# A change to a kernel

A Trainium2 kernel in Tile for eight cores. Each change is traced through the code before it is run; then its result is given, and at the end why.

## The inputs

From the reference program:

~~~python
kernel_name = 'mk_conv_preact_d2_conv_nhwc192_93ac73'
~~~

The reference program's inputs, by name, type and shape, before any split over the cores:

~~~text
x: bfloat16 [32, 56, 56, 192]
L0_conv_qkv_weight: bfloat16 [576, 192]
L0_conv_qkv_bias: bfloat16 [576]
L0_conv_proj_weight: bfloat16 [192, 192]
L0_conv_proj_bias: bfloat16 [192]
L0_conv_rel_bias_table: bfloat16 [169, 6]
L1_conv_Wv: bfloat16 [192, 192]
L1_conv_Wa: bfloat16 [192, 486]
L1_conv_ba: bfloat16 [486]
L1_conv_Wp: bfloat16 [192, 192]
L1_conv_bp: bfloat16 [192]
~~~

## The kernel

This version passes the check below. Parts that the changes do not touch are left out, as marked.

~~~python
from contextlib import nullcontext
import numpy as np
import ml_dtypes
import concourse.bass as bass
from concourse import mybir
from concourse.libnrt import PhysicalAddress
from concourse.replica_groups import get_dma_mask_from_physical
BF = mybir.dt.bfloat16
F32 = mybir.dt.float32
ALU = mybir.AluOpType
ACTF = mybir.ActivationFunctionType
AX = mybir.AxisListType
NIMG = 4
HW = 56
T = HW * HW
C = 192
SC = 32 ** -0.5
PIT = 60
PP = 58
def input_shard_spec():
    return {"x": (("core_a", "core_b", "hbm"), None, None, None)}
def _consts():
# ... lines 23 to 27 left out
    def g(a, b):
        same = (a[:, None] // 6 == b[None, :] // 6) & (a[:, None] >= 0) & (b[None, :] >= 0)
        return same.astype(np.float32) / 6.0
# ... lines 31 to 38 left out
    qq = (q >= 4).astype(int)
    def mask(row, col):
        reg = row * rr * 2 + col * qq
        return np.where(reg[:, None] != reg[None, :], -100.0, 0.0)
    def pair(a, b):
        out = np.zeros((128, 49), np.float32)
        out[0:49] = a
        out[64:113] = b
        return out
# ... lines 48 to 54 left out
    return c
def _ap(t, dims, off=0, p0=0):
    base = t.ap
    return bass.AP(t.tensor, t.offset + p0 * base[0][0] + off, dims)
def _compute(tc, ins, loc, nimg=NIMG, exchange=None):
    nc = tc.nc
    PE, DVE, ACT, POOL, SP = nc.tensor, nc.vector, nc.scalar, nc.gpsimd, nc.sync
    x = ins["x"].rearrange("b h w c -> b (h w) c")
    cs = {k: nc.inline_tensor(v, name="k_" + k) for k, v in _consts().items()}
    adram = nc.dram_tensor("adram", [nimg * 784, 1026], BF)
    with tc.sbuf_pool(name="res", bufs=1) as res, tc.sbuf_pool(name="w3", bufs=2) as w3:
        xT1 = res.tile([128, nimg, T], BF, name="xT1")
        xT2 = res.tile([128, nimg, T], BF, name="xT2")
        ident = res.tile([128, 128], BF, name="ident")
        gn = res.tile([128, 512], F32, name="gn")
        abd = [res.tile([128, 16, 756], BF, name=f"abd{i}") for i in range(2)]
        c0cm = tc.sbuf_pool(name="c0", bufs=1)
        c0 = c0cm.__enter__()
        wT1 = c0.tile([128, 576], BF, name="wT1")
        wT2 = c0.tile([128, 576], BF, name="wT2")
        pT1 = c0.tile([128, 192], BF, name="pT1")
        pT2 = c0.tile([128, 192], BF, name="pT2")
        pT1b = c0.tile([128, 128], BF, name="pT1b")
        pT2b = c0.tile([128, 128], BF, name="pT2b")
        sel = c0.tile([128, 98], BF, name="sel")
        msk = c0.tile([128, 245], BF, name="msk")
        tab1 = c0.tile([128, 6], BF, name="tab1")
        tab2 = c0.tile([128, 6], BF, name="tab2")
        bcol = c0.tile([128, 8], BF, name="bcol")
        wl = c0.tile([128, 486], BF, name="wl")
        wl2 = c0.tile([128, 486], BF, name="wl2")
        wa1 = res.tile([128, 486], BF, name="wa1")
        wa2 = res.tile([128, 486], BF, name="wa2")
        wv1 = res.tile([128, 192], BF, name="wv1")
        wv2 = res.tile([128, 192], BF, name="wv2")
        wp1 = res.tile([128, 192], BF, name="wp1")
        wp2 = res.tile([128, 192], BF, name="wp2")
        pbias = c0.tile([128, 2], F32, name="pbias")
        bias = res.tile([128, 6, 49], BF, name="bias")
        expB = res.tile([128, 6, 49], BF, name="expB")
        bqk = c0.tile([128, 4], F32, name="bqk")
# ... lines 96 to 98 left out
        def load_first():
# ... lines 100 to 116 left out
            ACT.dma_start(out=sel[:], in_=cs["sel"][:, :])
            def col(j, src, lo, n, p0=0):
                POOL.dma_start(out=bcol[p0:p0 + n, j:j + 1], in_=src[lo:lo + n].unsqueeze(1))
            for j in range(4):
                col(j, qb, 96 * j, 96)
# ... lines 122 to 142 left out
        def perms():
            def perm(dst, src, mul):
                DVE.tensor_scalar(out=dst.rearrange("p (q h) -> p q h", q=9),
                                  in0=src.rearrange("p (h q) -> p q h", q=9),
                                  scalar1=mul, scalar2=None, op0=ALU.mult)
            return [lambda: perm(wa1[:], wl[:], 0.25), lambda: perm(wa2[64:128], wl2[64:128], 0.25),
                    lambda: perm(wa2[0:1], wl2[0:1], 1.0)]
        pnames = {}
        def psp_name(psp):
            return pnames[id(psp)]
        def gn_pieces(stp, psp, src1, src2, res_, eps=1e-5, E=POOL):
            st = stp.tile([128, 2, 7, 6], F32, name="bnst")
            ag = stp.tile([128, 2, 2], F32, name="bnag")
            out, hold = [], []
            def s1(k):
                DVE.bn_stats(out=st[:, 0, k, :], in_=src1[:, 448 * k:448 * k + 448])
            def s2(k):
                DVE.bn_stats(out=st[64:128, 1, k, :], in_=src2[64:128, 448 * k:448 * k + 448])
            def both(k):
                s1(k)
                s2(k)
            if E is DVE:
                out += [lambda k=k, f=f: f(k) for f in (s1, s2) for k in range(7)]
            else:
                out += [lambda k=k: both(k) for k in range(7)]
            def final():
                DVE.memset(ag[0:64, 1, :], 0.0)
                DVE.bn_aggr(out=ag[:, 0, :], in_=st[:, 0])
                DVE.bn_aggr(out=ag[64:128, 1, :], in_=st[64:128, 1])
                m2 = stp.tile([128, 2, 1], F32, name="m2")
                DVE.tensor_tensor(out=m2[:], in0=ag[:, :, 0:1], in1=ag[:, :, 0:1], op=ALU.mult)
                DVE.tensor_tensor(out=ag[:, :, 1:2], in0=ag[:, :, 1:2], in1=m2[:], op=ALU.add)
                hold.append(m2)
            def final1():
                ps = psp.tile([128, 512], F32, name=psp_name(psp))
                PE.matmul(ps[:, 0:2], gn[:, 0:128], ag[:, 0, :], start=True, stop=False)
                PE.matmul(ps[:, 0:2], gn[:, 128:256], ag[:, 1, :], start=False, stop=True)
                PE.matmul(ps[:, 2:4], gn[:, 256:384], ag[:, 0, :], start=True, stop=False)
                PE.matmul(ps[:, 2:4], gn[:, 384:512], ag[:, 1, :], start=False, stop=True)
                hold.append(ps)
            def final2():
                m2, ps = hold
                mv = stp.tile([128, 2, 2], F32, name="mv")
                DVE.tensor_copy(mv[:].rearrange("p a b -> p (a b)"), ps[:, 0:4])
                sb = res_[0] if res_ else stp.tile([128, 2, 2], F32, name="sb")
                vr = stp.tile([128, 2, 1], F32, name="vr")
                mean, y = mv[:, :, 0:1], sb[:, :, 0:1]
                E.tensor_tensor(out=m2[:], in0=mean, in1=mean, op=ALU.mult)
                E.tensor_tensor(out=vr[:], in0=mv[:, :, 1:2], in1=m2[:], op=ALU.subtract)
                E.tensor_scalar(out=vr[:], in0=vr[:], scalar1=0.0, scalar2=eps, op0=ALU.max, op1=ALU.add)
                hold.extend([sb, vr, mean, y])
                if not res_:
                    res_.append(sb)
            def final3():
                m2, _, sb, vr, mean, y = hold
                I32 = mybir.dt.int32
                DVE.tensor_scalar(out=y.bitcast(I32), in0=vr[:].bitcast(I32), scalar1=1, scalar2=None,
                                  op0=ALU.logical_shift_right)
                DVE.tensor_scalar(out=y.bitcast(I32), in0=y.bitcast(I32), scalar1=-1, scalar2=0x5f3759df,
                                  op0=ALU.mult, op1=ALU.add)
                for _ in range(3):
                    E.tensor_tensor(out=m2[:], in0=y, in1=y, op=ALU.mult)
                    E.tensor_tensor(out=m2[:], in0=m2[:], in1=vr[:], op=ALU.mult)
                    E.tensor_scalar(out=m2[:], in0=m2[:], scalar1=-0.5, scalar2=1.5, op0=ALU.mult, op1=ALU.add)
                    E.tensor_tensor(out=y, in0=y, in1=m2[:], op=ALU.mult)
                E.tensor_tensor(out=m2[:], in0=mean, in1=y, op=ALU.mult)
                E.tensor_scalar(out=sb[:, :, 1:2], in0=m2[:], scalar1=-1.0, scalar2=None, op0=ALU.mult)
            out.append((final, final1, final2, final3))
            return out
        xp1s = [res.tile([128, 57, PP], BF, name=f"xp1_{i}") for i in range(2)]
        xp2s = [res.tile([128, 57, PP], BF, name=f"xp2_{i}") for i in range(2)]
        pl1s = [res.tile([128, 784], BF, name=f"pl1_{i}") for i in range(2)]
        pl2s = [res.tile([128, 784], BF, name=f"pl2_{i}") for i in range(2)]
        ptmp = res.tile([128, 14, 56], F32, name="ptmp")
        gn2 = {b: [res.tile([128, 2, 2], F32, name=f"gn2_{b}")] for b in range(nimg)}
        def prep_stats(b, psp):
            return gn_pieces(w3, psp, xT1[:, b, :], xT2[:, b, :], gn2[b])
        def prep_norm(b):
            xp1, xp2, pl1, pl2 = xp1s[b % 2], xp2s[b % 2], pl1s[b % 2], pl2s[b % 2]
            r = gn2[b]
            out = []
            def norm(j, h):
                sb, xp, xt = r[0], (xp1, xp2)[j], (xT1, xT2)[j]
                img = xt[:, b, :].rearrange("p (r c) -> p r c", r=56)[:, 28 * h:28 * h + 28]
                DVE.tensor_scalar(out=xp[:, 1 + 28 * h:29 + 28 * h, 2:58], in0=img, scalar1=sb[:, j, 0:1],
                                  scalar2=sb[:, j, 1:2], op0=ALU.mult, op1=ALU.add)
            def pool(j, h, step):
                xp, pl, sl = ((xp1, pl1, slice(0, 128)), (xp2, pl2, slice(64, 128)))[j]
                t = ptmp[sl]
                if step == 0:
                    POOL.tensor_tensor(out=t, in0=xp[sl, 1 + 28 * h:29 + 28 * h:2, 2:58],
                                       in1=xp[sl, 2 + 28 * h:29 + 28 * h:2, 2:58], op=ALU.add)
                    return
                POOL.tensor_tensor(out=pl[sl, 392 * h:392 * h + 392].rearrange("p (i j) -> p i j", i=14),
                                   in0=t[:, :, 0:56:2], in1=t[:, :, 1:56:2], op=ALU.add)
            for h in range(2):
                out += [[lambda j=j, h=h: norm(j, h)] + [lambda j=j, h=h, k=k: pool(j, h, k) for k in range(2)]
                        for j in range(2)]
            return out
        def weights(b, g, psp):
            pl1, pl2 = pl1s[b % 2], pl2s[b % 2]
            hold = []
            def first():
                L = psp.tile([128, 512], F32, name=psp_name(psp))
                hold.append(L)
                Lo = L[0:112, 0:486]
                PE.matmul(Lo, pl1[:, 112 * g:112 * g + 112], wa1[:], start=True, stop=False, skip_group_check=True)
                PE.matmul(Lo, pl2[:, 112 * g:112 * g + 112], wa2[:], start=False, stop=False, skip_group_check=True)
                nm = w3.tile([128, 54], BF, name="nm")
                hold.append(nm)
                DVE.tensor_reduce(out=nm[0:112], in_=Lo.rearrange("p (q h) -> p h q", q=9), axis=AX.X, op=ALU.max,
                                  negate=True)
            def second():
# ... lines 256 to 259 left out
                e = w3.tile([128, 486], BF, name="e")
                ACT.activation(e[0:112], Lo, ACTF.Exp, scale=SC)
                hold.append(e)
                s4 = w3.tile([128, 216], F32, name="s4")
                POOL.tensor_tensor(out=s4[0:112], in0=e[0:112, 0:216], in1=e[0:112, 216:432], op=ALU.add)
                POOL.tensor_tensor(out=s4[0:112, 0:108], in0=s4[0:112, 0:108], in1=s4[0:112, 108:216], op=ALU.add)
                rs = w3.tile([128, 54], F32, name="rs")
# ... lines 267 to 269 left out
            def third():
                e, rs = hold[2:]
                rb = w3.tile([128, 54], F32, name="rb")
                DVE.reciprocal(out=rb[0:112], in_=rs[0:112])
                an = w3.tile([128, 486], BF, name="an")
                DVE.tensor_tensor(out=an[0:112].rearrange("p (q h) -> p q h", q=9),
                                   in0=e[0:112].rearrange("p (q h) -> p q h", q=9),
                                   in1=_ap(rb[:], [[54, 112], [0, 9], [1, 54]]), op=ALU.mult)
                r0 = b * 784 + 112 * g
                SP.dma_start(out=bass.AP(adram[:, :].tensor, r0 * 1026, [[1026, 112], [108, 9], [1, 54]]),
                             in_=an[0:112].rearrange("p (q c) -> p q c", q=9))
            return first, second, third
        def weights_all(b, psp):
            return [weights(b, g, psp) for g in range(7)]
        def begin(f):
            if isinstance(f, tuple):
                f[0]()
                return list(f[1:])
            f()
            return []
        def run_all(fs):
            for f in fs:
                for g in begin(f):
                    g()
        As = {}
        def abd_load(b, g0, g1):
            k = 2 if g0 == 4 else (b + (g0 == 2)) % 2
            A = abd[k]
            nt = 8 * (g1 - g0)
            for n in range(0, 14, 2):
                off = (b * 784 + 112 * g0 + n) * 1026
                src = bass.AP(adram[:, :].tensor, off, [[108, 18], [14 * 1026, nt], [1, 108]])
                SP.dma_start(out=A[9 * n:9 * n + 18, 0:nt, 54 * n:54 * n + 108], in_=src)
            for g in range(g0, g1):
                As[(b, g)] = (A, 8 * (g - g0), (16, 16, 8)[k] * 756)
        NCH = nimg * 8
        zall = res.tile([128, NCH * 24], F32, name="zall")
        ENG = {mybir.EngineType.PE, mybir.EngineType.DVE, mybir.EngineType.Activation, mybir.EngineType.Pool}
        def layer0(safe):
# ... lines 309 to 315 left out
            ):
                NB = 2
                pnames[id(psO)] = "O"
                xns = [[a1.tile([128, T + 16], BF, name=f"xn{j}_{i}") for j in range(2)] for i in range(2)]
                qks = [a1.tile([96, 4, 408], BF, name=f"qk_{i}") for i in range(NB)]
                vts = [a1.tile([128, 4, 6, 33], BF, name=f"vt_{i}") for i in range(3)]
                Ps = [a1.tile([128, 1192], BF, name=f"P_{i}") for i in range(NB)]
                def gn_apply(b, E=POOL):
                    r = []
                    *stats, fin = gn_pieces(a2, psO, xT1[:, b, :], xT2[:, b, :], r, E=E)
                    xns_ = xns[b % 2]
                    ps_, is_ = T + 16, nimg * T
                    def norm(E, j, o, i):
                        sb = r[0]
                        if E is ACT:
                            ACT.activation(_ap(xns_[j][:], *o), _ap((xT1, xT2)[j][:, b, :], *i), ACTF.Identity,
                                           scale=sb[:, j, 0:1], bias=sb[:, j, 1:2])
                        else:
                            E.tensor_scalar(out=_ap(xns_[j][:], *o), in0=_ap((xT1, xT2)[j][:, b, :], *i),
                                            scalar1=sb[:, j, 0:1], scalar2=sb[:, j, 1:2], op0=ALU.mult, op1=ALU.add)
                    def wrap(Es):
                        for j in range(2):
                            norm(Es[j], j, ([[ps_, 128], [392, 7], [7, 7], [1, 4]], 343),
                                 ([[is_, 128], [392, 7], [56, 7], [1, 4]], 56 * 3 + 52))
                            norm(Es[j], j, ([[ps_, 128], [392, 7], [7, 7], [1, 3]], 343 + 4),
                                 ([[is_, 128], [392, 7], [56, 7], [1, 3]], 56 * 3))
                    def row(wi, Es):
                        for j in range(2):
                            for (ra, rb, u) in ([(0, 7, 7 * wi + 3)] if wi < 7 else [(0, 4, 52), (4, 7, 0)]):
                                n = rb - ra
                                norm(Es[j], j, ([[ps_, 128], [7, n], [49, 7], [1, 7]], 392 * wi + 7 * ra),
                                     ([[is_, 128], [56, n], [7, 7], [1, 7]], 56 * u + 3))
                                if wi == 7:
                                    norm(Es[j], j, ([[ps_, 128], [7, n], [1, 4]], 392 * wi + 343 + 7 * ra),
                                         ([[is_, 128], [56, n], [1, 4]], 56 * u + 52))
                                    norm(Es[j], j, ([[ps_, 128], [7, n], [1, 3]], 392 * wi + 343 + 7 * ra + 4),
                                         ([[is_, 128], [56, n], [1, 3]], 56 * u))
                    return stats, fin, wrap, [lambda Es=(ACT, POOL), wi=wi: row(wi, Es) for wi in range(8)]
# ... lines 354 to 362 left out
                if not safe:
# ... lines 364 to 375 left out
                    bps = psM.tile([128, 512], F32, name="mm")
# ... lines 377 to 379 left out
                    pps = psM.tile([128, 512], F32, name="mm")
# ... lines 381 to 383 left out
                    PE.matmul(pps[:, 1:2], pT2b[:], bcol[:, 5:6], start=False, stop=True)
                    def setup():
                        bview = bps[0:49, 0:294].rearrange("p (n a j) -> p j a n", a=2, j=3)
                        for p0 in (0, 64):
                            DVE.tensor_copy(bias[p0:p0 + 49].rearrange("p (j a) n -> p j a n", a=2), bview)
                        DVE.tensor_tensor(out=pbias[:], in0=pps[:, 0:2], in1=bcol[:, 6:8], op=ALU.add)
                        ACT.activation(expB[:], bias[:], ACTF.Exp)
                else:
                    for b in range(nimg):
                        for t in range(28):
                            xr = a2.tile([128, 192], BF, name="xr")
                            SP.dma_start(out=xr[0:112], in_=x[b, 112 * t:112 * t + 112, :])
                            for j, xt in enumerate((xT1, xT2)):
                                ps = psM.tile([128, 512], F32, name="mm")
                                PE.matmul(ps[:, 0:112], xr[0:112, 64 * j:64 * j + 128], ident[0:112, 0:112], start=True, stop=True)
                                DVE.tensor_copy(xt[:, b, 112 * t:112 * t + 112], ps[:, 0:112])
                    biasT = a1.tile([128, 6, 49], BF, name="biasT")
                    DVE.memset(biasT[:], 0.0)
                    ps = psM.tile([128, 512], F32, name="mm")
                    for p0 in (0, 64):
                        for h in range(6):
                            PE.matmul(ps[p0:p0 + 49, 49 * h:49 * h + 49], bias[p0:p0 + 49, h, :],
                                      ident[p0:p0 + 49, p0:p0 + 49], start=True, stop=True)
                        DVE.tensor_copy(biasT[p0:p0 + 49], ps[p0:p0 + 49, 0:294].rearrange("p (h n) -> p h n", h=6))
                    for f in gn0[0] + list(gn0[1]):
                        f()
                    def setup():
                        pass
                def front_qk(ch, js):
                    b, wi = divmod(ch, 8)
                    xn1, xn2 = xns[b % 2]
                    r1 = xn1[:, 392 * wi:392 * wi + 392]
                    r2 = xn2[:, 392 * wi:392 * wi + 392]
                    qk = qks[ch % NB]
                    for j in js:
                        ps = psM.tile([128, 512], F32, name="mm")
                        PE.matmul(ps[0:96, 0:392], wT1[:, 96 * j:96 * j + 96], r1, start=True, stop=False)
                        PE.matmul(ps[0:96, 0:392], wT2[:, 96 * j:96 * j + 96], r2, start=False, stop=True)
                        ACT.activation(qk[:, j, 0:392], ps[0:96, 0:392], ACTF.Identity, bias=bqk[0:96, j:j + 1],
                                       scale=SC if j < 2 else 1.0)
                def front(ch):
                    for hp in range(2):
                        front_qk(ch, (2 * hp, 2 * hp + 1))
                        front_v(ch, hp)
                def front_v(ch, hp):
                    b, wi = divmod(ch, 8)
                    xn1, xn2 = xns[b % 2]
                    vt = vts[ch % 3]
                    ps = psM.tile([128, 512], F32, name="mm")
                    for k in range(2):
                        for par in range(2):
                            o = ps[64 * par:64 * par + 64, 192 * k:192 * k + 192]
                            w0 = 392 * wi + 49 * (4 * hp + 2 * k + par)
                            PE.matmul(o, xn1[:, w0:w0 + 64], wT1[:, 384:576], start=True, stop=False, skip_group_check=True)
                            PE.matmul(o, xn2[:, w0:w0 + 64], wT2[:, 384:576], start=False, stop=True, skip_group_check=True)
                    DVE.tensor_copy(vt[:, 2 * hp:2 * hp + 2, :, 0:32],
                                    ps[:, 0:384].rearrange("p (k h e) -> p k h e", k=2, h=6))
                def qk_mms(S, ch, a, c, bia, extra=None):
                    wi = ch % 8
                    qk = qks[ch % NB]
                    first = True
                    for j in range(3):
                        st = True
                        if bia is not None:
                            PE.matmul(S[:, j, 0:392], ident[:], _ap(bia[:], [[294, 128], [49, 2], [0, 4], [1, 49]], 98 * j),
                                      start=True, stop=False, skip_group_check=True)
                            st = False
                        if wi == 7:
                            PE.matmul(S[:, j, 0:392], ident[:], _ap(msk[:], [[245, 128], [0, 2], [1, 196]]),
                                      start=st, stop=False, skip_group_check=True)
                        else:
                            o = S[:, j, 0:392].rearrange("p (a e) -> p a e", a=2)[:, :, 147:196]
                            PE.matmul(o, ident[:], _ap(msk[:], [[245, 128], [0, 2], [1, 49]], 196),
                                      start=st, stop=False, skip_group_check=True)
                    for pr in range(4):
                        for hh in range(2):
# ... lines 460 to 476 left out
                def scores(ch):
                    P = Ps[ch % NB]
                    mx = None
                    if safe:
                        S = psA.tile([128, 3, 512], F32, name="S")
                        qk_mms(S, ch, 0, 2, biasT)
                        mx = a2.tile([128, 24], BF, name="mx")
                        DVE.tensor_reduce(out=mx[:].rearrange("p (j e) -> p j e", j=3),
                                          in_=S[:, :, 0:392].rearrange("p j (e n) -> p j e n", n=49),
                                          axis=AX.X, op=ALU.max, negate=True)
                    S = psA.tile([128, 3, 512], F32, name="S")
                    qk_mms(S, ch, 2, 0, bias if safe else None, mx)
                    ACT.activation(P[:, 0:1176].rearrange("p (j e) -> p j e", j=3), S[:, :, 0:392], ACTF.Exp)
                    if not safe:
                        pv = P[:, 0:1176].rearrange("p (h k n) -> p h k n", h=6, k=4)
                        POOL.tensor_tensor(out=pv, in0=pv, in1=_ap(expB[:], [[294, 128], [49, 6], [0, 4], [1, 49]]), op=ALU.mult)
                ons, ots = {}, {}
                def av(ch):
                    P, vt = Ps[ch % NB], vts[ch % 3]
                    on = a2.tile([128, 4, 192], BF, name="on")
                    for hc in range(2):
                        O = psO.tile([128, 512], F32, name="O")
                        for k in range(2):
                            pr = 2 * hc + k
                            for h in range(6):
                                hh, r = divmod(h, 3)
                                for par in range(2):
                                    sl = slice(64 * par, 64 * par + 49)
                                    p0 = (r * 2 + hh) * 196 + pr * 49
                                    PE.matmul(O[64 * par:64 * par + 64, 198 * k + 33 * h:198 * k + 33 * h + 33],
                                              P[sl, p0:p0 + 64], vt[sl, pr, h, :], start=True, stop=True, skip_group_check=True)
                        Ov = O[:, 0:396].rearrange("p (e c) -> p e c", c=33)
                        z0 = 24 * ch + 12 * hc
                        DVE.reciprocal(out=zall[:, z0:z0 + 12], in_=Ov[:, :, 32])
                        DVE.tensor_tensor(out=on[:, 2 * hc:2 * hc + 2, :].rearrange("p k (h e) -> p (k h) e", h=6),
                                          in0=Ov[:, :, 0:32], in1=_ap(zall[:], [[NCH * 24, 128], [1, 12], [0, 32]], z0), op=ALU.mult)
                    ons[ch] = on
                def transp(ch):
                    on = ons.pop(ch)
                    ot = []
                    for j in range(2):
                        ps = psM.tile([128, 512], F32, name="mm")
                        for pr in range(4):
                            PE.matmul(ps[:, 98 * pr:98 * pr + 98], on[:, pr, 64 * j:64 * j + 128], sel[:], start=True, stop=True)
                        o = a2.tile([128, 392], BF, name=f"o{j}")
                        ACT.activation(o[:], ps[:, 0:392], ACTF.Copy)
                        ot.append(o)
                    ots[ch] = ot
                def proj(ch):
                    b, wi = divmod(ch, 8)
                    ot = ots.pop(ch)
                    v1, v2 = (o[:].rearrange("p (w r c) -> p r w c", w=8, r=7) for o in ot)
                    for (l1, l2, dst, sl, j) in ((pT1[:, 0:128], pT2[:, 0:128], xT1, slice(0, 128), 0),
                                                 (pT1b[:], pT2b[:], xT2, slice(64, 128), 1)):
                        ps = psM.tile([128, 512], F32, name="mm")
                        po = ps[:, 0:392]
                        PE.matmul(po, l1, v1, start=True, stop=False)
                        PE.matmul(po, l2, v2, start=False, stop=True)
                        pv = po.rearrange("p (r c) -> p r c", r=7)
                        img = dst[sl, b, :].rearrange("p (r c) -> p r c", r=56)
                        rows = [(0, 7, 7 * wi + 3)] if wi < 7 else [(0, 4, 52), (4, 7, 0)]
                        for (ra, rb, u) in rows:
                            for (ca, cb, uc) in ((0, 53, 3), (53, 56, 0)):
                                d = img[:, u:u + rb - ra, uc:uc + cb - ca]
                                DVE.scalar_tensor_tensor(out=d, in0=pv[sl, ra:rb, ca:cb], scalar=pbias[sl, j:j + 1],
                                                         in1=d, op0=ALU.add, op1=ALU.add)
                plan, after = {}, {}
                def put(ch, f, *later):
                    plan.setdefault(ch, []).append(f)
                    for d, g in later:
                        after.setdefault(ch + d, []).append(g)
                def put_stats(chs, stats, fin):
                    for ch, f in zip(chs, stats):
                        put(ch, f)
                    put(chs[-1], fin[0], (1, fin[1]), (1, fin[2]), (2, fin[3]))
                for wi in range(3, 8):
                    put(wi - 3, gn0[3][wi])
                for b, chs in zip(range(1, nimg), ((0, 0, 1, 1, 2, 2, 3), (4, 5, 6, 7, 8, 9, 10), (12, 13, 14, 15, 16, 17, 18))):
                    stats, fin, wrap, rows_ = gn_apply(b)
                    put_stats(chs, stats, fin)
                    put(8 * b - 3, lambda wrap=wrap: wrap((ACT, POOL)))
                    for wi in range(8):
                        put(8 * b - 3 + wi, rows_[wi])
                last = []
                if not safe:
                    clear = clears()
                    for k in range(len(clear)):
                        put(k, clear[k])
                    for k, f in enumerate(perms()):
                        put((11, 12, 15)[k], f)
                    put(17, prefill)
                    if nimg == NIMG:
                        *stats, fin = prep_stats(0, psO)
                        put_stats((9, 10, 11, 12, 13, 14, 15), stats, fin)
                        pools = []
                        for ch, (f, p0, p1) in zip((17, 18, 18, 19), prep_norm(0)):
                            put(ch, f)
                            pools += [p0, p1]
                        for k, f in enumerate(pools):
                            put(18 + k - (k > 6), f)
                        *stats, fin = prep_stats(1, psO)
                        put_stats((19, 20, 20, 21, 22, 24, 26), stats, fin)
                        for ch, (f, g, h) in zip((22, 23, 24, 25, 26, 27, 28), weights_all(0, psO)):
                            put(ch, f, (1, g), (2, h))
                        put(28, lambda: abd_load(0, 0, 2))
                        put(30, lambda: abd_load(0, 2, 4))
                if safe or nimg != NIMG:
                    last = prep_stats(0, psO) + [tuple(t) for t in prep_norm(0)] + prep_stats(1 % nimg, psO) + weights_all(0, psO)
                    last += [lambda: abd_load(0, 0, 2), lambda: abd_load(0, 2, 4)]
                gn0[3][0]()
                gn0[2]((DVE, DVE))
                gn0[3][1]()
                front(0)
                gn0[3][2]()
                setup()
                for ch in range(NCH + 1):
                    for f in after.get(ch, []):
                        f()
                    if ch < NCH:
                        scores(ch)
                    if ch > 0:
                        av(ch - 1)
                    if ch == NCH - 1 and not safe:
                        ranges(0, 24 * ch - 24)
                    if ch == NCH and not safe:
                        ranges(1, 24 * ch)
                        flags(psO)
                    if ch + 1 < NCH:
                        front(ch + 1)
                    if ch > 0:
                        transp(ch - 1)
                    work = plan.get(ch, [])
                    for f in work[:1]:
                        f()
                    if ch > 0:
                        proj(ch - 1)
                    for f in work[1:]:
                        f()
                run_all(last)
        def clears():
            def pads():
                for t in xp1s + xp2s:
                    POOL.memset(t[:, 0, :], 0.0)
                    POOL.memset(t[:, :, 0:2], 0.0)
            out = [pads]
            for t in pl2s:
                def f(t=t):
                    POOL.memset(t[0:64, :], 0.0)
                    POOL.memset(t[0:1, :], 1.0)
                out.append(f)
            az = [a[:].rearrange("p a b -> p (a b)").bitcast(F32) for a in abd[:2]]
            return out + [lambda a=a, k=k: POOL.memset(a[:, 864 * k:864 * k + 864], 0.0) for a in az for k in range(7)]
        def prefill():
            for b in range(nimg):
                for k in range(2):
                    SP.dma_start(out=adram[784 * b + 392 * k:784 * b + 392 * k + 392, :].flatten().rearrange("(p f) -> p f", p=112),
                                 in_=abd[k][0:112].rearrange("p a b -> p (a b)")[:, 0:3591])
        fr = res.tile([128, 6], F32, name="fr")
        fk = res.tile([128, 6], F32, name="fk")
        flag = res.tile([1, 1], mybir.dt.int32, name="flag")
        fone = res.tile([128, 1], F32, name="fone")
        fsum = res.tile([128, 1], F32, name="fsum")
        def ranges(k, hi, lo=[0]):
            z = zall[:, lo[0] if k else 0:hi]
            lo[0] = hi
            DVE.tensor_reduce(out=fr[:, 2 * k:2 * k + 1], in_=z, axis=AX.X, op=ALU.max)
            DVE.tensor_reduce(out=fr[:, 2 * k + 1:2 * k + 2], in_=z, axis=AX.X, op=ALU.min)
            if k == 0:
                DVE.memset(fone[:], 1.0)
                DVE.tensor_reduce(out=fr[:, 4:5], in_=bias[:], axis=AX.XY, op=ALU.max)
                DVE.tensor_reduce(out=fr[:, 5:6], in_=bias[:], axis=AX.XY, op=ALU.min)
        def flags(psp):
            for j, (lim, op) in enumerate(((1e30, ALU.is_le), (1e-30, ALU.is_ge)) * 2 + ((40.0, ALU.is_le), (-40.0, ALU.is_ge))):
                DVE.tensor_scalar(out=fk[:, j:j + 1], in0=fr[:, j:j + 1], scalar1=lim, scalar2=None, op0=op)
            DVE.tensor_reduce(out=fsum[:], in_=fk[:], axis=AX.X, op=ALU.add)
            fp = psp.tile([128, 512], F32, name="O")
            PE.matmul(fp[0:1, 0:1], fsum[:], fone[:], start=True, stop=True)
            DVE.tensor_scalar(out=flag[:], in0=fp[0:1, 0:1], scalar1=767.5, scalar2=None, op0=ALU.is_lt)
# ... lines 655 to 668 left out
        ):
            pnames[id(psN)] = "mm"
            abd.append(b1.tile([128, 8, 756], BF, name="abd2"))
            for k in range(4):
                POOL.memset(abd[2][:].rearrange("p a b -> p (a b)").bitcast(F32)[:, 756 * k:756 * k + 756], 0.0)
            ys2s = [b1.tile([128, 448], BF, name=f"ys2_{i}") for i in range(2)]
# ... lines 675 to 678 left out
            land = [b1.tile([128, 7, 768], BF, name=f"land{i}") for i in range(3)]
            sends = []
            def deliver(b, g, ob):
                if exchange is None:
                    SP.dma_start(out=loc[b][448 * g:448 * g + 448, :].rearrange("(p a) c -> p (a c)", a=4), in_=ob)
                else:
                    sends.append((b, g, ob))
            def im2col(b, i):
                xp1, xp2 = xp1s[b % 2], xp2s[b % 2]
                xc = b3.tile([128, 2, 252], BF, name="xc")
                d = [[57 * PP, 128], [2, 28], [PP, 3], [1, 3]]
                DVE.tensor_copy(_ap(xc[:], [[504, 128], [9, 28], [3, 3], [1, 3]]), _ap(xp1[:], d, 2 * i * PP + 1))
                DVE.tensor_copy(_ap(xc[:], [[504, 128], [9, 28], [3, 3], [1, 3]], 252), _ap(xp2[:], d, 2 * i * PP + 1))
                xcs[(b, i)] = xc
            def values(b, i):
                xc = xcs.pop((b, i))
                vp = psN.tile([128, 512], F32, name="mm")
                for half in range(2):
                    o = vp[0:126, 192 * half:192 * half + 192]
                    PE.matmul(o, xc[:, 0, 126 * half:126 * half + 126], wv1[:], start=True, stop=False)
                    PE.matmul(o, xc[:, 1, 126 * half:126 * half + 126], wv2[:], start=False, stop=True)
                vs = b3.tile([128, 2, 192], BF, name="vs")
                ACT.activation(vs[0:126].rearrange("p a c -> p (a c)"), vp[0:126, 0:384], ACTF.Copy)
                vss[(b, i)] = vs
            def aggregate(b, i):
# ... lines 704 to 706 left out
                if ii == 0:
                    Y[(b, g)] = (psY.tile([128, 512], F32, name="Y0"), psY.tile([128, 512], F32, name="Y1"), set())
# ... lines 709 to 731 left out
            def fold_out(b, g):
                Y0, Y1, _ = Y.pop((b, g))
                ys1 = b2.tile([128, 448], BF, name="ys1")
                ys2 = ys2s[g % 2]
                ACT.activation(ys1[:], Y0[:, 0:448], ACTF.Copy)
                ACT.activation(ys2[64:128], Y1[64:128, 0:448], ACTF.Copy)
                ob = b4.tile([128, 4, 192], BF, name="ob")
                yss[(b, g)] = (ys1, ys2, ob)
            def project(b, g, k):
                ys1, ys2, ob = yss[(b, g)]
                ps = psN.tile([128, 512], F32, name="mm")
                for u in range(2):
                    a = 2 * k + u
                    p0, p1 = 448 * g + a, 448 * g + 448
                    o = ps[0:112, 192 * u:192 * u + 192]
                    PE.matmul(ps[0:112, 192 * u:192 * u + 128], xT1[:, b, p0:p1:4], ident[:], start=u == 0,
                              stop=False, skip_group_check=True)
                    PE.matmul(ps[0:112, 192 * u + 128:192 * u + 192], xT2[:, b, p0:p1:4],
                              ident[:, 64:128], start=False, stop=False, skip_group_check=True)
                    PE.matmul(o, ys1[:, a::4], wp1[:], start=False, stop=False, skip_group_check=True)
                    PE.matmul(o, ys2[:, a::4], wp2[:], start=False, stop=True, skip_group_check=True)
                ACT.activation(ob[0:112, 2 * k:2 * k + 2].rearrange("p a c -> p (a c)"), ps[0:112, 0:384], ACTF.Copy)
                if k == 1:
                    yss.pop((b, g))
                    deliver(b, g, ob[0:112].rearrange("p a c -> p (a c)"))
            opened = []
            def open_exchange():
                if exchange is not None:
                    e = len(opened)
                    opened.append(exchange(e // 7, e % 7, land[e % 3][0:112]))
            def send_exchange():
                if sends and exchange is not None:
                    b, g, ob = sends.pop(0)
                    opened[7 * b + g](ob)
            rows = [(b, i) for b in range(nimg) for i in range(28)]
            with tc.manual_schedule(engines=ENG | {mybir.EngineType.SP}):
                im2col(*rows[0])
                im2col(*rows[1])
                values(*rows[0])
                tail, late = [], {}
                for t, (b, i) in enumerate(rows):
                    g, ii = divmod(i, 4)
                    if i == 0:
                        todo = {}
                        if b + 1 < nimg:
                            for k, (f, p0, p1) in enumerate(prep_norm(b + 1)):
                                todo[k] = (f, ((2 + k, p0), (3 + k, p1)))
                            for k, (f, h, l) in enumerate(weights_all(b + 1, psN)):
                                todo[11 + 2 * k - k // 6] = (f, ((1, h), (4, l)))
                        if b + 2 < nimg:
                            *st, fin = prep_stats(b + 2, psN)
                            for k, f in enumerate(st):
                                todo[(4, 5, 6, 7, 8, 9, 10)[k]] = (f, ())
                            todo[12] = (fin[0], tuple((1 + j, f) for j, f in enumerate(fin[1:])))
                    if i == 0 and b:
                        abd_load(b, 2, 4)
                    if i == 2:
                        abd_load(b, 4, 5)
                    if i == 9:
                        abd_load(b, 5, 7)
                    if i == 24 and b + 1 < nimg:
                        abd_load(b + 1, 0, 2)
                    if ii == 0:
                        send_exchange()
                    if t >= 6 and ii == 2:
                        open_exchange()
                    if t + 2 < len(rows):
                        im2col(*rows[t + 2])
                    if t + 1 < len(rows):
                        values(*rows[t + 1])
                    if tail and ii >= 2:
                        tail.pop(0)()
                    for f in late.pop(t, []):
                        f()
                    if i in todo:
                        f, later = todo[i]
                        f()
                        for d, h in later:
                            late.setdefault(t + d, []).append(h)
                    aggregate(b, i)
                    if ii == 0 and t > 0:
                        bp, ip = rows[t - 1]
                        fold_out(bp, ip // 4)
                        tail = [lambda k=k, bp=bp, ip=ip: project(bp, ip // 4, k) for k in range(2)]
                for k in sorted(late):
                    for f in late[k]:
                        f()
                fold_out(nimg - 1, 6)
                project(nimg - 1, 6, 0)
                send_exchange()
                open_exchange()
                project(nimg - 1, 6, 1)
                send_exchange()
def kernel(tc, ins, outs):
    nc = tc.nc
    out = outs[0].rearrange("b h w c -> b (h w) c")
    def route(phys, node_id, logical):
        home = logical - logical % 8
        chip = [PhysicalAddress.from_phys(phys // 8 * 8 + p, node_id=node_id) for p in range(8)]
        (pa,) = [c for c in chip if c.to_logical() == home]
        return {"pid": pa.pnc, "routing_id": pa.rid, "dma_engine_mask": get_dma_mask_from_physical(phys, pa.phys)}
    def arrivals(arm):
        chip = [PhysicalAddress.from_phys(arm.pa.phys // 8 * 8 + p, node_id=arm.pa.node_id) for p in range(8)]
        return sum(bin(route(c.phys, c.node_id, c.to_logical())["dma_engine_mask"]).count("1")
                   for c in chip if c.to_logical() != arm.logical)
    def exchange(b, g, land):
        p0, n = 448 * g * C, 768
        block = tc.collective(replica_groups=[list(range(8))], shared_outs=[land], sems=1, alternate_barrier_sems=True)
        cc = block.__enter__()
# ... lines 841 to 856 left out
~~~

## The check

Each version is built for the chip and then run in the instruction-level simulator with its race detector on. The run must end, and the outputs must be finite and agree with the reference within bounds. A version can fail by a data race, a semaphore race, a deadlock, NaN or inf, wrong values, a read of memory that it has not written, or a refusal by the build. The simulator fills memory that was never written with NaN and refuses most reads of bytes that still belong to an earlier tile. Tile gives a tile its slot at its first write; tiles of one tag take their slots in the order in which the code first writes them, while other ready work may be reordered; a deadlock over slots is found when the kernel is built.

## Change 1, to the kernel above

~~~diff
--- before.py
+++ after.py
@@ -150,7 +150,7 @@
         pnames = {}
         def psp_name(psp):
             return pnames[id(psp)]
-        def gn_pieces(stp, psp, src1, src2, res_, eps=1e-5, E=POOL):
+        def gn_pieces(stp, psp, src1, src2, res_, eps=1e-5, E=POOL, halves=True):
             st = stp.tile([128, 2, 7, 6], F32, name="bnst")
             ag = stp.tile([128, 2, 2], F32, name="bnag")
             out, hold = [], []
@@ -163,6 +163,8 @@
                 s2(k)
             if E is DVE:
                 out += [lambda k=k, f=f: f(k) for f in (s1, s2) for k in range(7)]
+            elif halves:
+                out += [lambda k=k, f=f: f(k) for k in range(7) for f in (s1, s2)]
             else:
                 out += [lambda k=k: both(k) for k in range(7)]
             def final():
@@ -215,8 +217,8 @@
         pl2s = [res.tile([128, 784], BF, name=f"pl2_{i}") for i in range(2)]
         ptmp = res.tile([128, 14, 56], F32, name="ptmp")
         gn2 = {b: [res.tile([128, 2, 2], F32, name=f"gn2_{b}")] for b in range(nimg)}
-        def prep_stats(b, psp):
-            return gn_pieces(w3, psp, xT1[:, b, :], xT2[:, b, :], gn2[b])
+        def prep_stats(b, psp, halves=False):
+            return gn_pieces(w3, psp, xT1[:, b, :], xT2[:, b, :], gn2[b], halves=halves)
         def prep_norm(b):
             xp1, xp2, pl1, pl2 = xp1s[b % 2], xp2s[b % 2], pl1s[b % 2], pl2s[b % 2]
             r = gn2[b]
@@ -421,10 +423,6 @@
                         PE.matmul(ps[0:96, 0:392], wT2[:, 96 * j:96 * j + 96], r2, start=False, stop=True)
                         ACT.activation(qk[:, j, 0:392], ps[0:96, 0:392], ACTF.Identity, bias=bqk[0:96, j:j + 1],
                                        scale=SC if j < 2 else 1.0)
-                def front(ch):
-                    for hp in range(2):
-                        front_qk(ch, (2 * hp, 2 * hp + 1))
-                        front_v(ch, hp)
                 def front_v(ch, hp):
                     b, wi = divmod(ch, 8)
                     xn1, xn2 = xns[b % 2]
@@ -540,58 +538,70 @@
                                 d = img[:, u:u + rb - ra, uc:uc + cb - ca]
                                 DVE.scalar_tensor_tensor(out=d, in0=pv[sl, ra:rb, ca:cb], scalar=pbias[sl, j:j + 1],
                                                          in1=d, op0=ALU.add, op1=ALU.add)
-                plan, after = {}, {}
-                def put(ch, f, *later):
-                    plan.setdefault(ch, []).append(f)
-                    for d, g in later:
-                        after.setdefault(ch + d, []).append(g)
-                def put_stats(chs, stats, fin):
-                    for ch, f in zip(chs, stats):
-                        put(ch, f)
-                    put(chs[-1], fin[0], (1, fin[1]), (1, fin[2]), (2, fin[3]))
+                plan = {}
+                def put(ch, slot, f):
+                    plan.setdefault((ch, slot), []).append(f)
+                def work(ch, slot):
+                    for f in plan.pop((ch, slot), []):
+                        f()
+                def put_stats(slots, stats, fin):
+                    for (ch, slot), f in zip(slots, stats):
+                        put(ch, slot, f)
+                    ch = slots[-1][0] + (slots[-1][1] == "B")
+                    put(ch, "A", fin[0])
+                    put(ch + 1, "M", fin[1])
+                    put(ch + 1, "A", fin[2])
+                    put(ch + 2, "S", fin[3])
+                AAB = lambda *chs: [(ch, k) for ch in chs for k in "AAB"]
                 for wi in range(3, 8):
-                    put(wi - 3, gn0[3][wi])
-                for b, chs in zip(range(1, nimg), ((0, 0, 1, 1, 2, 2, 3), (4, 5, 6, 7, 8, 9, 10), (12, 13, 14, 15, 16, 17, 18))):
+                    put(wi - 3, "B", gn0[3][wi])
+                where = {1: [(-1, "B")] * 6 + AAB(0, 1) + [(2, "A")] * 2, 2: AAB(3, 4, 5, 6) + [(7, "A")] * 2,
+                         3: AAB(8, 14) + [(15, "B"), (16, "B")] + AAB(17) + [(18, "A")] * 3}
+                for b in range(1, nimg):
                     stats, fin, wrap, rows_ = gn_apply(b)
-                    put_stats(chs, stats, fin)
-                    put(8 * b - 3, lambda wrap=wrap: wrap((ACT, POOL)))
-                    for wi in range(8):
-                        put(8 * b - 3 + wi, rows_[wi])
+                    put_stats(where[b], stats, fin)
+                    put(8 * b - 4, "B", rows_[0])
+                    put(8 * b - 3, "B", lambda wrap=wrap: wrap((ACT, POOL)))
+                    for wi in range(1, 8):
+                        put(8 * b - 4 + wi, "B", rows_[wi])
                 last = []
-                if not safe:
-                    clear = clears()
-                    for k in range(len(clear)):
-                        put(k, clear[k])
+                if safe:
+                    last = prep_stats(0, psO) + [tuple(t) for t in prep_norm(0)] + weights_all(0, psO)
+                    last += [lambda: abd_load(0, 0, 2), lambda: abd_load(0, 2, 4)]
+                else:
+                    for k, f in enumerate(clears()):
+                        put((0, 0, 1, 1, 2, 2, 3, 3, 6, 6, 7, 7, 8, 8, 9, 9, 10)[k], "B", f)
                     for k, f in enumerate(perms()):
-                        put((11, 12, 15)[k], f)
-                    put(17, prefill)
-                    if nimg == NIMG:
-                        *stats, fin = prep_stats(0, psO)
-                        put_stats((9, 10, 11, 12, 13, 14, 15), stats, fin)
-                        pools = []
-                        for ch, (f, p0, p1) in zip((17, 18, 18, 19), prep_norm(0)):
-                            put(ch, f)
-                            pools += [p0, p1]
-                        for k, f in enumerate(pools):
-                            put(18 + k - (k > 6), f)
-                        *stats, fin = prep_stats(1, psO)
-                        put_stats((19, 20, 20, 21, 22, 24, 26), stats, fin)
-                        for ch, (f, g, h) in zip((22, 23, 24, 25, 26, 27, 28), weights_all(0, psO)):
-                            put(ch, f, (1, g), (2, h))
-                        put(28, lambda: abd_load(0, 0, 2))
-                        put(30, lambda: abd_load(0, 2, 4))
-                if safe or nimg != NIMG:
-                    last = prep_stats(0, psO) + [tuple(t) for t in prep_norm(0)] + prep_stats(1 % nimg, psO) + weights_all(0, psO)
-                    last += [lambda: abd_load(0, 0, 2), lambda: abd_load(0, 2, 4)]
+                        put(19 + k, "A", f)
+                    put(12, "B", prefill)
+                    *stats, fin = prep_stats(0, psO, True)
+                    put_stats(AAB(9, 10, 11, 12) + [(13, "A")] * 2, stats, fin)
+                    pools = []
+                    for ch, (f, p0, p1) in zip((15, 15, 16, 16), prep_norm(0)):
+                        put(ch, "A", f)
+                        pools += [p0, p1]
+                    for ch, f in zip((15, 16, 17, 18, 19, 20, 22, 23), pools):
+                        put(ch, "B", f)
+                    for ch, fs in zip((22, 23, 24, 25, 26, 27, 28), weights_all(0, psO)):
+                        for c, k, f in zip((ch, ch, ch + 1), "MNA", fs):
+                            put(c, k, f)
+                    put(26, "B", lambda: abd_load(0, 0, 2))
+                    put(28, "B", lambda: abd_load(0, 2, 4))
+                def qkv(ch, js, hp):
+                    if ch < NCH:
+                        front_qk(ch, js)
+                        if hp is not None:
+                            front_v(ch, hp)
                 gn0[3][0]()
                 gn0[2]((DVE, DVE))
                 gn0[3][1]()
-                front(0)
+                qkv(0, (0, 1), 0)
+                qkv(0, (2, 3), 1)
+                setup()
                 gn0[3][2]()
-                setup()
+                work(-1, "B")
                 for ch in range(NCH + 1):
-                    for f in after.get(ch, []):
-                        f()
+                    work(ch, "S")
                     if ch < NCH:
                         scores(ch)
                     if ch > 0:
@@ -601,17 +611,19 @@
                     if ch == NCH and not safe:
                         ranges(1, 24 * ch)
                         flags(psO)
-                    if ch + 1 < NCH:
-                        front(ch + 1)
+                    qkv(ch + 1, (0, 1), 0)
+                    work(ch, "M")
+                    qkv(ch + 1, (2, 3), None)
+                    work(ch, "N")
                     if ch > 0:
                         transp(ch - 1)
-                    work = plan.get(ch, [])
-                    for f in work[:1]:
-                        f()
+                    work(ch, "A")
+                    if ch + 1 < NCH:
+                        front_v(ch + 1, 1)
                     if ch > 0:
                         proj(ch - 1)
-                    for f in work[1:]:
-                        f()
+                    work(ch, "B")
+                assert not plan
                 run_all(last)
         def clears():
             def pads():
@@ -773,16 +785,25 @@
                     g, ii = divmod(i, 4)
                     if i == 0:
                         todo = {}
+                        def at(row, f, *later):
+                            todo.setdefault(row, []).append((f, later))
+                        def at_stats(rows_, n):
+                            *st, fin = prep_stats(n, psN)
+                            for k, f in zip(rows_, st):
+                                at(k, f)
+                            at(rows_[-1] + 1, fin[0], *((1 + j, f) for j, f in enumerate(fin[1:])))
                         if b + 1 < nimg:
+                            r0 = 6 if b == 0 else 0
                             for k, (f, p0, p1) in enumerate(prep_norm(b + 1)):
-                                todo[k] = (f, ((2 + k, p0), (3 + k, p1)))
+                                at(r0 + k, f, (2 + k, p0), (3 + k, p1))
+                            r0 = 14 if b == 0 else 11
                             for k, (f, h, l) in enumerate(weights_all(b + 1, psN)):
-                                todo[11 + 2 * k - k // 6] = (f, ((1, h), (4, l)))
-                        if b + 2 < nimg:
-                            *st, fin = prep_stats(b + 2, psN)
-                            for k, f in enumerate(st):
-                                todo[(4, 5, 6, 7, 8, 9, 10)[k]] = (f, ())
-                            todo[12] = (fin[0], tuple((1 + j, f) for j, f in enumerate(fin[1:])))
+                                at(r0 + 2 * k - k // 6, f, (1, h), (4, l))
+                        if b == 0:
+                            at_stats((0, 0, 1, 1, 2, 2, 3), 1)
+                            at_stats((9, 10, 11, 13, 15, 17, 19), 2)
+                        elif b + 2 < nimg:
+                            at_stats((4, 5, 6, 7, 8, 9, 10), b + 2)
                     if i == 0 and b:
                         abd_load(b, 2, 4)
                     if i == 2:
@@ -803,8 +824,7 @@
                         tail.pop(0)()
                     for f in late.pop(t, []):
                         f()
-                    if i in todo:
-                        f, later = todo[i]
+                    for f, later in todo.get(i, []):
                         f()
                         for d, h in later:
                             late.setdefault(t + d, []).append(h)
~~~

### Trace

**Step 1. Hunks in order.**
- `gn_pieces` gains `halves`. With `E=POOL, halves=True` it returns 14 pieces (s1, s2 alternating); otherwise 7 `both` pieces. It touches `bnst`.
- `prep_stats` gains `halves=False`.
- `front` is removed.
- The layer-0 plan is rebuilt on keys (chunk, slot) with slots S, M, N, A, B. Statistics, `rows_`, `clears`, `perms`, `prefill`, `prep_norm(0)`, `weights_all(0)` and `abd_load` all move. `prep_stats(1, psO)` leaves layer 0, also in the `safe` list.
- The chunk loop is split by `qkv`/`front_v`, and `assert not plan` is added.
- In the second phase `todo` holds lists. For b = 0, statistics of image 1 take rows 0 to 3, `prep_norm(1)` starts at row 6, weights of image 1 start at row 14, and statistics of image 2 take rows 9 to 19.

**Step 2. Are the slot lists long enough?** `where[1]` is 6 + 6 + 2 = 14, `where[2]` is 12 + 2 = 14, and `where[3]` is 6 + 2 + 3 + 3 = 14. `AAB(9,10,11,12)` plus 2 is 14 for `prep_stats(0, psO, True)`. `clears()` gives 1 + 2 + 14 = 17 entries against 17 chunk numbers. Nothing is cut off by `zip`.

**Step 3. Does each layer-0 normalisation follow its statistics?**
- b = 1: the last slot is (2,A); final at (2,A), final1 (3,M), final2 (3,A), final3 (4,S). `rows_[0]` is at (4,B), after it.
- b = 2: the last slot is (7,A), final3 is at (9,S), and `rows_[0]` is at (12,B).
- b = 3: the last slot is (18,A), final3 is at (20,S), and `rows_[0]` is at (20,B).
- `prep_stats(0)`: the last slot is (13,A), final3 is at (15,S), and `prep_norm(0)` starts at (15,A).

The statistics of image 0 begin at (9,A), and `proj(7)` was issued in chunk 8, so they see finished rows of `xT1`. These orders hold.

**Step 4. Are the rows of `xns` ready for `front_qk`?** Row wi of image b is written at (8b-4+wi, B) and read by `qkv(8b+wi, ...)` in chunk 8b+wi-1, three chunks later. The wrap at (8b-3, B) precedes row 7. For image 0, row 2 moves after `qkv(0, ...)`, while row 1 is still before it. `front_v(0,1)` loads 64 columns from w0 = 49·7 = 343, up to 407, so 15 columns of chunk 1 are read, and row 1 is written by then. Row 2 follows before chunk 1's front. This closes.

**Step 5. PSUM tags in the reordered loop.** final1 takes an "O" tile at M and final2 reads it at A of the same chunk, with no `av` between. A weights tile L is written at (ch,M), and `second` at (ch,N) is its remaining PSUM use as far as printed, since `third` takes only `e, rs = hold[2:]`. The pool depths and part of `second` are left out. No cycle shows in the printed order.

**Step 6. Layer-0 weights and `adram`.**
- `perms` run at (19..21, A), before g = 0 at (22,M).
- The pool pieces at 15, 16, 17, 18 finish the h = 0 half of `pl1` and `pl2`. The h = 1 half ends at (23,B), and g = 3, which spans columns 336 to 447, runs at 25.
- `prefill` at (12,B) follows the last clear at (10,B).
- `abd_load(0,0,2)` at (26,B) needs thirds at (23,A) and (24,A). `abd_load(0,2,4)` at (28,B) needs (25,A) and (26,A).

All keys lie within chunks -1 to 32 and use called slots, so `assert not plan` is satisfied.

**Step 7. Second phase, b = 0: who writes `gn2[1][0]` before its first read?** The tile is `gn2_1` in `res`. In the old code it was written by `prep_stats(1, psO)` in layer 0, in both the fast and the safe paths. Both calls are gone, so its only remaining writer is `at_stats((0, 0, 1, 1, 2, 2, 3), 1)`.

Running it by hand, `prep_stats(1, psN)` gives 7 `both` pieces at rows 0, 0, 1, 1, 2, 2, 3. Then `at(rows_[-1] + 1, fin[0], *((1 + j, f) for j, f in enumerate(fin[1:])))` puts `final` at row 3 + 1 = 4, with later offsets 1, 2 and 3. At t = 4, `late.setdefault(t + d, [])` therefore places final1 at t = 5, final2 at t = 6 and final3 at t = 7.

Does any piece before final3 write sb? final2 writes `mv`, `m2` and `vr`, and only forms the views `mean, y = mv[:, :, 0:1], sb[:, :, 0:1]`. The first write to sb is in final3: `DVE.tensor_scalar(out=y.bitcast(I32), ...)` for column 0, and its last line for `sb[:, :, 1:2]`. So sb is unwritten until t = 7.

**Step 8. When does the first read come?** With b = 0, `r0 = 6`, and `at(r0 + k, f, ...)` puts norm(0,0) at row 6, norm(1,0) at row 7, and the others at 8 and 9. At t = 6 the code runs `late.pop(6)` (final2), then `todo[6]`, which is norm(0,0):

`DVE.tensor_scalar(out=xp[:, 1 + 28 * h:29 + 28 * h, 2:58], in0=img, scalar1=sb[:, j, 0:1], scalar2=sb[:, j, 1:2], ...)`

It reads both columns of `gn2_1` one row before final3 writes them. At t = 7 `late` runs ahead of `todo`, so only norm(0,0) is too early.

Could a dependency turn the order round? The read is traced before the write, so the tracked edge is write-after-read: final3 waits for the norm, not the reverse. The section is also under `tc.manual_schedule`. No earlier printed line writes `gn2_1`; `gn2[0]` is a different tile. Whether the lines left out do so does not show, but the tile is created for this purpose and no name of it is handed elsewhere.

**Step 9. The remaining second-phase places.**
- Pool pieces of image 1 fall at t = 8, 9, 10, 11 for h = 0 and 12 to 15 for h = 1. Weights g = 0 is at 14 and g = 3 at 20, so they are in order.
- The thirds for g = 0 and 1 fall at 18 and 20, before `abd_load(1,0,2)` at t = 24. g = 3's third at 24 precedes t = 28, g = 4's at 26 precedes t = 30, and g = 6's at 29 precedes t = 37.
- Statistics of image 2 end with final at row 20 and final3 at 23, before image 1's row 0.
- For b = 1, statistics of image 3 put final at row 11 and final3 at 14, before image 2's row 0.

Only image 1's first norm is misplaced.

**Step 10. Weighing.** The early read is certain on every schedule, because the only writer comes later in program order and is held behind the reader. `gn2_1` has no written bytes at that point, so this should be met as a read of never-written memory. If the run went on, the NaN fill would spread through `xp1s[1]`, `pl1s[1]` and the weights of image 1, so NaN is the second possibility. A refusal at build over a tile read before its first write is a third. The forecast is a failure by reading unwritten memory.

Verdict before the run: it reads memory that it has not written, or goes out of bounds (chance of passing: 4 in 100).

### Result

The version read memory that it had not written, or went out of bounds.

~~~text
concourse.bass_interp.WorkerFailure: Worker process crashed during simulation: 1 (exit code 1), 2 (exit code 1), 3 (exit code 1), 4 (exit code 1), 5 (exit code 1), 6 (exit code 1), 7 (exit code 1), 8 (exit code 1)
Worker 1 raised RuntimeError: Attempt to read data for sbuf tensor gn2_1_142 (id: 45) accessed memory that's uninitialized
(The other workers' errors are in this exception's `raised`, and on stderr.)
~~~

## Trying a fix

Steps 7 and 8 found this. `gn2_1_142` in worker 1's RuntimeError is tile `gn2_1`; the norm at row 6 reads it before final3, at t = 7. All 8 workers crashed. The norms must start no earlier than row 7, where `late` precedes `todo`; moving `r0` leaves the statistics untouched.

~~~diff
--- before.py
+++ after.py
@@ -794,5 +794,5 @@
                             at(rows_[-1] + 1, fin[0], *((1 + j, f) for j, f in enumerate(fin[1:])))
                         if b + 1 < nimg:
-                            r0 = 6 if b == 0 else 0
+                            r0 = 7 if b == 0 else 0
                             for k, (f, p0, p1) in enumerate(prep_norm(b + 1)):
                                 at(r0 + k, f, (2 + k, p0), (3 + k, p1))
~~~

The first norm then follows final3 at t = 7. The other norms fall at 8 to 10 and the pool pieces at 9 to 16. The h = 0 half ends at 12, before weights g = 0 at 14; the h = 1 half ends at 16, before g = 3 at 20. Images 2 and 3 keep their places. What remains is a fault in left-out lines, hidden so far by the early stop. Chance of passing: 89 in 100.

The patched version passed the check.

The run confirms that starting the norms of image 1 at row 7 closes the early read, and that nothing behind it fails the check; the patched version was not run on a chip. The patch cures the fault by one row. It gives up one row of the distance between the norms and pool pieces of image 1 and its weights at row 14. The printed rows of images 2 and 3 show no like slip.

## Why change 1 failed

In the kernel before change 1 the layer-0 calls wrote the tile before the second phase began. By the code a chip is harmed too: the norm would scale part of image 1 by stale SBUF bytes (not run).

The trace in hindsight. Steps 7 and 8 decided it. A recount of the list lengths, second-phase row numbers and pool-piece times gives the same values. The "otherwise" in step 1 is to be read for `E=POOL`: with `E is DVE` there are 14 pieces, as before. Step 4 errs twice about image 0, without changing its outcome. Its key (8b-4+wi, B) holds for images 1 to 3 only: rows 3 to 7 of image 0 are written at (wi-3, B), two chunks before `qkv` reads them. Row 2 of image 0 already came after `front(0)`; the change only moves it behind `setup()`.

Step 5 rested on left-out pool depths and part of `second`, and step 8 left open an unseen writer of `gn2_1`. The message settles that second doubt: nothing had written the bytes read. The patched version keeps the layer-0 plan unchanged, so its pass supports steps 2 to 6 in the simulator. Step 10's alternatives, NaN first or a build refusal, did not occur.

To carry over. When a statistic's computation moves into the same loop as its consumer, count the row at which its last deferred piece actually writes the result, and compare it with the row of the first read.
